# A change to a kernel

A Trainium2 kernel in raw Bass. Each change is traced through the code before it is run; then its result is given, and at the end why.

## The inputs

From the reference program:

~~~python
kernel_name = 'mk_xattn_ffn_d2_seqx_r4_72fc23'
~~~

The reference program's inputs, by name, type and shape:

~~~text
x: float32 [4, 512, 256]
ctx_1024: float32 [4, 512, 256]
L0_xattn_Wq: float32 [256, 256]
L0_xattn_bq: float32 [256]
L0_xattn_Wk: float32 [256, 256]
L0_xattn_bk: float32 [256]
L0_xattn_Wv: float32 [256, 256]
L0_xattn_bv: float32 [256]
L0_xattn_Wo: float32 [256, 256]
L0_xattn_bo: float32 [256]
L0_ffn_W_up: float32 [1024, 256]
L0_ffn_W_down: float32 [256, 1024]
L0_ffn_W_q: float32 [512, 256]
L0_ffn_keys: float32 [4, 64, 2, 64]
L0_ffn_down_embed: float32 [1024, 256]
L0_ffn_up_embed: float32 [1024, 256]
L1_xattn_Wq: float32 [256, 256]
L1_xattn_Wk: float32 [256, 256]
L1_xattn_Wv: float32 [256, 256]
L1_ffn_ln_gamma: float32 [256]
L1_ffn_ln_beta: float32 [256]
L1_ffn_gate_w: float32 [8, 256]
L1_ffn_w1: float32 [8, 512, 256]
L1_ffn_w2: float32 [8, 256, 512]
~~~

## The kernel

This version passes the check below. Parts that the changes do not touch are left out, as marked.

~~~python
from collections import Counter, namedtuple
from contextlib import ExitStack
import numpy as np
import concourse.bass as bass
from concourse import mybir
ALU = mybir.AluOpType
ACT = mybir.ActivationFunctionType
AX = mybir.AxisListType.X
F32 = mybir.dt.float32
F32R = mybir.dt.float32r
F16 = mybir.dt.float16
U32 = mybir.dt.uint32
P = 128
B, T, D = 4, 512, 256
# ... lines 15 to 17 left out
NG = H // HG
NU = NG * TT
# ... lines 20 to 27 left out
LASTU = B * NU
# ... lines 29 to 34 left out
FC = FF // P
NE = 1024
EC = NE // P
RH, NK, RD = 4, 64, 64
NX = NE // NK
YK = NK // 2
DELTA = 2.0 ** -22
NTL = B * TT
FRONT, YBANK = 6, 7
RING, KEEP = 3, (3, 3, 2, 3)
ME, MF = 8, 512
MC = MF // P
EPS = 1e-5
SEED, NEWTON = 0x5F3759DF, 3
NTOK = B * T
CAP = NTOK
NTILE = (2 * NTOK - ME) // P + ME
XROWS = ME * CAP + NTILE * P
XW = D + ME + 2
EW = 4 * MC * D
TAB = {"expert": (0, ME), "upto": (ME, (ME - 1) * ME), "tile": (ME + (ME - 1) * ME, NTILE)}
TAB["row"] = (sum(TAB["tile"]), 1)
TAB["base"] = (sum(TAB["row"]), ME)
TAB["token"] = (sum(TAB["base"]), B * TT)
NTAB = sum(TAB["token"])
def shape_constants():
    k = np.arange(T)
    rows = np.zeros((NB + 1, 2, T), np.float32)
    for c in range(TT):
        here = (k // P == c)
        rows[2 * c, 0] = np.where(here, -1, 0)
        rows[2 * c + 1, 0] = np.where(here, k - P * c, 0)
        rows[2 * c, 1] = np.where(here, 0, np.abs(k - P * c))
        rows[2 * c + 1, 1] = np.sign(k // P - c)
    rows[NB, 0] = 1
    i = np.arange(P)
    sel = np.zeros((2 * NK, 2, NX, YK), np.float32)
    for j in range(2):
        for y in range(YK):
            sel[YK * j + y, j, :, y] = 1
        for x in range(NX):
            sel[NK + x, j, x, :] = 1
    low = np.stack([(i % HALF) // DH == part for part in (1, 2)], 1).astype(np.float32)
    e = np.arange(ME)
    tab = np.zeros((P, NTAB), np.float32)
    def put(name, value):
        at, n = TAB[name]
        tab[:, at:at + n] = value
    put("expert", e)
    put("upto", (e[None, :] <= e[:-1, None]).reshape(-1))
    put("tile", np.arange(NTILE))
    put("row", i[:, None])
    put("base", CAP * e)
    put("token", P * np.arange(B * TT)[None, :] + i[:, None])
    return {
        "c_tab": tab, "c_before": (i[:, None] < i[None, :]).astype(np.float16),
        "c_ident": np.eye(P, dtype=np.float32),
        "c_dist": np.abs(i[:, None] - i[None, :]).astype(np.float32),
        "c_rows": rows, "c_low": low,
        "c_sel": sel.reshape(2 * NK, -1),
    }
Job = namedtuple("Job", "n kind b i by done bank after")
EMPTIED_BY_ACT = ("xt", "v", "on", "gt", "wr", "gb")
# ... lines 98 to 104 stand in the diff
AHEAD_B = {57: ("nx", 0), 58: ("ns", 0), 59: ("ns", 1), 60: ("nt", 0), 61: ("nt", 1), 62: ("nx", 1)}
SPLIT_OUT = (8, 15, 20, 27, 32, 39, 44, 51)
LOAD_RAW = (15, 16, 22, 28, 34, 40)
BUSY = {LASTU + 5: 2, LASTU + 13: 3}
STEPS = (range(-HG, LASTU + 9), range(-HG, LASTU + 18))
PREPARE_1 = {-18: ("k", 0), -17: ("k", 1), -14: ("xt", 0), -13: ("xt", 1), -12: ("q", 0), -11: ("q", 1), -10: ("v", 0), -9: ("v", 1)}
PREPARED = ((None, PREPARE_1, PREPARE, PREPARE), (None, PREPARE_SECOND, PREPARE, PREPARE))
STACKS = (None, 10, 12, 12)
NEXT_CTX = ((2, -9), (-HG, -9))
def attention_jobs():
    n, count, table, at, turn, last = 0, {"a": 0, "d": 0}, [], {}, Counter(), {}
    for L in range(2):
        steps = {}
        def add(U, kind, b, i):
            nonlocal n
            by = "a" if kind in EMPTIED_BY_ACT else "d"
            count[by] += 1
            if L == 0 and U != "first" and U > LASTU:
                banks = LAST
            else:
                banks = AHEAD if L == 0 and U != "first" and U < 0 else EARLY if L and U < 0 else JBANK
            bank = banks[turn[banks] % len(banks)]
            turn[banks] += 1
            job = Job(n, kind, b, i, by, count[by], bank, last.get(bank))
            at[L, kind, b, i] = last[bank] = job
            steps.setdefault(U, []).append(job)
            n += 1
        steps["first"] = []
        scored = 0
        for kind, i in FIRST if L == 0 else ():
            add("first", kind, 0, i)
        for U in STEPS[L]:
            steps.setdefault(U, [])
            extra = []
            for b in range(B):
                prepare = PREPARED[L][b]
                if b and U - NU * b in prepare:
                    extra.append((prepare[U - NU * b][0], b, prepare[U - NU * b][1]))
                late = (FINISH, ROUTE)[L]
                if U - NU * b in late:
                    extra.append((late[U - NU * b][0], b, late[U - NU * b][1]))
            if L == 0 and U in START:
                extra.append((START[U][0], 0, START[U][1]))
            if L == 0 and U in AHEAD_B:
                extra.append((AHEAD_B[U][0], 0, AHEAD_B[U][1]))
# ... lines 150 to 156 stand in the diff
            if U == -1:
                if L == 0:
                    add(U, "v", 0, 0)
                add(U, "m", 0, 0)
                if L == 0:
                    add(U, "v", 0, 1)
            if U == 2:
                add(U, "m", 0, 1)
            if U % 4 == 1 and 1 < U < LASTU - 3:
                add(U, "m", (U + 3) // NU, (U + 3) % NU // 4)
        table.append(steps)
    return table, at, n, count
def front_order():
    order = []
    for s in range(NTL + 3):
        if 0 <= s - 3 < NTL:
            order += [("at", s - 3, 0), ("at", s - 3, 1)]
        if s + 2 < NTL:
            order.append(("sim", s + 2, 0))
        if s % 2 and (s + 3) // 2 < NTL // 2:
            order.append(("xt", (s + 3) // 2, 0))
        if s in (13, 14):
            order.append(("k", 0, s - 13))
        if s == 15:
            order += [("v", 0, 0), ("v", 0, 1), ("cx", 0, 0), ("cx", 0, 1), ("q", 0, 0), ("q", 0, 1)]
        if 2 <= s + 1 < NTL:
            order.append(("T", s + 1, 0))
    return order
def ring_order():
    order = []
    for s in range(NTL + 1):
        if s < NTL:
            order += [("S", s, h) for h in range(RH)]
        if s:
            order.append(("ff", s - 1, 0))
    return order
class Own:
    def __init__(self, eng, sem):
        self.eng, self.sem, self.k = eng, sem, 0
    def __call__(self, ins):
        ins.then_inc(self.sem, 1)
        self.k += 1
    def wait(self):
        self.eng.wait_ge(self.sem, self.k)
def build(nc, a, out):
    ctx = ExitStack()
    with ctx:
        sb = lambda name, shape, dt=F32: ctx.enter_context(nc.sbuf_tensor(name, shape, dt))
        sem = lambda name: ctx.enter_context(nc.semaphore(name))
        rows = nc.dram_tensor("qk_rows", (2, B, 4, 3, P, T), F32, kind="Internal").ap()
        xg = nc.dram_tensor("expert_rows", (XROWS, XW), F32, kind="Internal").ap()
        yg = nc.dram_tensor("expert_out", (2 * NTOK, D), F32, kind="Internal").ap()
        wx = nc.dram_tensor("expert_weights_split", (ME, P, EW), F32, kind="Internal").ap()
        w_first = sb("w_first", [P, 4, KC, D])
        wo = w_first[:, 3]
        wq, wk, wv = [[w_first[:, i], sb(f"w{name}1", [P, KC, D])] for i, name in enumerate("qkv")]
        gw = sb("gw", [P, KC, ME + 1])
        gcol = sb("gcol", [P, 2 * KC])
        gbc = sb("gbc", [P, 2, ME])
        gwb = sb("gwb", [P, KC, ME])
        bqk = sb("bqk", [P, 2, KC])
        bvc = sb("bvc", [P, KC])
        bo_bc = sb("bo_bc", [P, D])
# ... lines 220 to 355 left out
        ps = ctx.enter_context(nc.psum_tensor("ps", [P, 8, 512], F32))
# ... lines 357 to 370 left out
        s_job = sem("job_psum"); s_jd = sem("job_emptied_dve"); s_ja = sem("job_emptied_act")
# ... lines 372 to 405 left out
        def _(sp):
# ... lines 407 to 427 left out
            def load_stacks(L, b, g):
                if b:
                    sp.wait_ge(s_st, 2 * (LASTU * L + NU * (b - 1) + 4 * g + 3) + 2)
# ... lines 431 to 463 left out
            def attention(L):
                for U in STEPS[L]:
                    for b in range(B):
                        u = U - NU * b
# ... lines 468 to 542 left out
        def _(pool):
# ... lines 544 to 648 left out
            for U in range(LASTU):
# ... lines 650 to 669 left out
                e, part = divmod(U - 5, 6)
# ... lines 671 to 721 left out
                pool.sem_inc(s_r2, 1)
            def add_heads(n):
                for i, h in enumerate((2, 0, 1)):
                    pool.wait_ge(s_w4, RH * n + i + 2)
                    if i:
                        pool.wait_ge(s_sum, 3 * n + i)
                    pool.tensor_tensor(weight(n, 3), weight(n, 3), weight(n, h), ALU.add).then_inc(s_sum, 1)
            pool.wait_ge(s_wl, 1)
            for s in range(NTL + 2):
                if s < NTL:
                    pool.wait_ge(s_pm, RH * s + 1)
                if s >= 2:
                    add_heads(s - 2)
                if s < NTL:
                    clamped_pairs(s)
                if s == 4:
                    rstd1_newton(1)
                if s in (10, 13):
                    rstd2_newton(s // 13, s // 13 + 1)
            def load_expert(e, i):
                n = EW // 4
                at_e = (ME - 1 - e) * EW
                pool.dma_start(wexp[:, at_e + i * n:at_e + (i + 1) * n].bitcast(F32), wx[e, :, i * n:(i + 1) * n]).then_inc(s_wx[e], 16)
            def ln3_newton(b):
                half = root[:, 0, 0:2 * TT]
                pool.wait_ge(s_seed, b + 1)
                for i in range(NEWTON):
                    own(pool.tensor_tensor(half, flat(rs3), flat(rs3), ALU.mult))
                    own.wait()
                    own(pool.tensor_tensor(half, half, flat(vv), ALU.mult))
                    own.wait()
                    own(pool.tensor_scalar(half, half, -0.5, 1.5, ALU.mult, ALU.add))
                    own.wait()
                    own(pool.tensor_tensor(flat(rs3), flat(rs3), half, ALU.mult))
                    own.wait()
                pool.sem_inc(s_rs3, 1)
            def norm3(b):
                pool.wait_ge(s_rs3, b + 1)
                if b >= 2:
                    pool.wait_ge(s_sent[b % 2], 16 * 2 * TT)
                for t in range(TT):
                    pool.tensor_scalar(pay[:, b % 2, t, 0:D], x_tok[:, b, t, :], mv3[:, t, 0:1], rs3[:, 0, t:t + 1],
                                       ALU.subtract, ALU.mult).then_inc(s_ln3, 1)
            def send_rows(b, blocks):
                pool.wait_ge(s_ln3, TT * (b + 1))
                pool.wait_ge(s_rows, b + 1)
                pool.wait_ge(s_zero, 64)
                for t in blocks:
                    for s in range(2):
                        pool.indirect_dma_start(xg, bass.IndirectOffsetOnAxis(ap=rowi[:, b, s, t:t + 1], axis=0), pay[:, b % 2, t, :], None,
                                                bounds_check=XROWS - 1, oob_is_err=False).then_inc(s_sent[b % 2], 16)
            norm(1, 1)
            for U in STEPS[1]:
                if U >= 6 and U % 4 == 2 and U - 6 < LASTU - 4:
                    b, g = divmod((U - 6) // 4, NG)
                    cols = slice(64 * g, 64 * g + 64)
                    pool.wait_ge(s_jd, at[1, "ot", b, g].done)
                    pool.tensor_tensor(x_tok[:, b, :, cols], x_tok[:, b, :, cols], on[:, :, cols], ALU.add).then_inc(s_res, 1)
                if U == 2:
                    rstd2_newton(2, 4)
                if U in (7, 23):
                    norm(1, 2 + (U - 7) // NU)
                b, part = divmod(U - 21, NU)
# ... lines 785 to 794 stand in the diff
                    if U == 11:
                        pool.wait_ge(s_rowin, 16 * 2)
                    load_expert((U - 11) // 8, (U - 11) // 2 % 4)
                if U in range(41, 57, 2):
                    if U == 41:
                        pool.wait_ge(s_job, at[1, "v", B - 1, 1].n + 1)
                        pool.wait_ge(s_dw, rows_out(2 * B))
                    load_expert(2 + (U - 41) // 8, (U - 41) // 2 % 4)
            for j in range(NTILE):
                if j == 0:
                    pool.wait_ge(s_tile, 1)
                pool.wait_ge(s_meta, j + 1)
                pool.wait_ge(s_y, j + 1)
                pool.indirect_dma_start(yg, bass.IndirectOffsetOnAxis(ap=dest[:, j:j + 1], axis=0), yo[:, j % 3, :], None,
                                        bounds_check=2 * NTOK - 1, oob_is_err=False).then_inc(s_yo[j % 3], 16)
        @block.scalar
        def _(act):
            for dst, src in ((wk[0][:], kcut(a["wk0"])), (bqk[:, 1, :], a["bk"])):
                act.dma_start(dst, src).then_inc(s_wk, 16)
            for dst, src in ((wq[0][:], kcut(a["wq0"])), (bqk[:, 0, :], a["bq"]), (wv[0][:], kcut(a["wv0"]))):
                act.dma_start(dst, src).then_inc(s_wqk, 16)
            def empty(L, job):
                act.wait_ge(s_job, job.n + 1)
                src = ps[:, job.bank, :]
                if job.kind == "xt":
                    act.copy(xnT[:, job.i, :], src).then_inc(s_ja, 1)
                if job.kind == "on":
                    if L == 0 and job.b == B - 1 and job.i == 0:
                        act.wait_ge(s_top, 2)
                    act.copy(xnT[:, job.i, :], src).then_inc(s_ja, 1)
                if job.kind == "nx":
                    if job.i == 0:
                        act.wait_ge(s_dw, rows_out(B))
                    act.copy(xst[job.i][:, 0].rearrange("p k t -> p (k t)"), src).then_inc(s_bh, 1)
                if job.kind == "nt":
                    act.copy(turned[job.i][:, 0], src).then_inc(s_bh, 1)
                if job.kind == "gt":
                    act.copy(xnT3[:, job.i, :], src).then_inc(s_ja, 1)
                if job.kind == "wr":
                    act.copy(wret[:, 0, job.i, :], src)
                    act.copy(wret_full[:, job.i, :], src).then_inc(s_ja, 1)
                if job.kind == "gb":
                    act.copy(bo_full, src[:, 0:D])
                    act.copy(gbc[:], src[:, D:D + 2 * ME].rearrange("p (i e) -> p i e", i=2)).then_inc(s_ja, 1)
                if job.kind == "v":
                    if L == 0 and job.b == 0 and job.i == 0:
                        act.wait_ge(s_ms, 5)
                    for h in range(2):
                        ins = act.activation(v_aug[:, job.b % 2, 2 * job.i + h, :, 0:DH],
                                             src[:, h * D:(h + 1) * D].rearrange("p (h c) -> p h c", c=DH), ACT.Relu if L else ACT.Copy)
                    ins.then_inc(s_ja, 1)
                if job.kind in "kq":
                    which = int(job.kind == "k")
                    if L or job.b:
                        if L == 0 and job.b == 1 and which:
                            act.wait_ge(s_dk, 64)
                        else:
                            act.wait_ge(s_dw, rows_out(B * L + job.b))
                    dst = hl[:, 2 * which + job.i, 0]
                    if L == 0:
                        if job.kind == "q" and job.b == 0:
                            act.wait_ge(s_conv, 2)
                        act.activation(dst, src, ACT.Identity, bias=bqk[:, which, job.i:job.i + 1]).then_inc(s_hi, 1)
                    else:
                        act.activation(dst, src, ACT.Relu).then_inc(s_hi, 1)
            def attention(L):
# ... lines 861 to 869 left out
                for U in STEPS[L]:
# ... lines 871 to 880 left out
                    if U >= 5 and U % 4 == 1 and U - 5 < LASTU:
                        n = (Ug - 5) // 4
                        act.wait_ge(s_pv, 4 * n + 4)
                        if U > 5:
                            act.wait_ge(s_job, at[L, "ot", (U - 9) // NU, (U - 9) % NU // 4].n + 1)
# ... lines 886 to 901 left out
                    if L == 1 and U >= 30 and U % NU == 14 and U < 30 + LASTU:
                        act.wait_ge(s_gm, (U - 30) // NU + 1)
                        act.activation(ee[:], lg2[:], ACT.Exp).then_inc(s_ge, 1)
                    for half in range(2):
# ... lines 906 to 911 left out
                        if half == 0:
                            for job in table[L][U]:
                                if job.kind in ("xt", "k", "q", "v", "on", "gt", "wr", "gb", "nx", "nt"):
# ... lines 915 to 1070 left out
        def _(pe):
# ... lines 1072 to 1082 left out
            def extra(L, job, part):
# ... lines 1084 to 1087 left out
                if job.kind in ("xt", "on", "gt") and part == 0:
                    src = {"xt": xn, "on": on, "gt": x_tok[:, b]}[job.kind]
                    if job.kind == "on":
                        pe.wait_ge(s_jd, at[L, "ot", b, NG - 1].done)
                    for t in range(TT):
                        if job.kind == "xt" and i == 0:
                            pe.wait_ge(s_ln if b else s_ln0, TT * ((B - 1) * L + b - 1 if b else L) + t + 1)
                        if job.kind == "gt" and i == 0 and t == 0:
# ... lines 1096 to 1098 left out
                if job.kind == "gl" and part == 0:
                    pe.wait_ge(s_ja, at[1, "gt", b, 1].done)
# ... lines 1101 to 1138 left out
                if job.kind == "rk" and part == 0:
# ... lines 1140 to 1163 left out
            def score(L, job):
                v, i = divmod(job.i, 4)
# ... lines 1166 to 1174 left out
            def scores_by_key(L, U, half):
                b, u = divmod(U, NU)
                g, c = divmod(u, TT)
# ... lines 1178 to 1187 left out
            def values(L, U):
                b, u = divmod(U, NU)
                g, c = divmod(u, TT)
# ... lines 1191 to 1214 left out
            def turn_max(L, job):
                bank_free(job)
                pe.wait_ge(s_jd, at[L, "s", job.b, 16 * job.i + 15].done)
                n = NG * (B * L + job.b) + job.i
                pe.transpose(ps[0:HG * TT, job.bank, 0:P], negmax[:, n % 2, :], ident[:]).then_inc(s_job, 1)
            def first_pairs(kind):
                which, src = (1, ctxT[:, 0]) if kind == "k" else (0, xnT)
                for e in range(2):
                    for k in range(KC):
                        ins = pe.matmul(ps[:, 2 + 2 * (kind == "q") + e, :], wfirst[:, which, k, e, :], src[:, k, :], start=(k == 0), stop=(k == KC - 1))
                    ins.then_inc(s_fps, 1)
            def attention(L):
                if L == 0:
                    pe.wait_ge(s_ms, 3)
                    keep_busy(6)
                    pe.wait_ge(s_wk, 16 * 2)
                else:
                    pe.wait_ge(s_u, RH * NTL)
                    pe.wait_ge(s_pm, RH * NTL)
                    pe.wait_ge(s_fs, NTL)
                if L == 0:
                    pe.wait_ge(s_ctx[0], 16)
                    pe.wait_ge(s_wf, 1)
                    first_pairs("k")
                    pe.wait_ge(s_ci, 16 * NCI)
                for job in table[L]["first"]:
                    if job.kind == "k" and job.i == 1:
                        pe.wait_ge(s_conv, 2)
                        pe.wait_ge(s_wqk, 16 * 3)
                        pe.wait_ge(s_ja, at[0, "xt", 0, 1].done)
                        first_pairs("q")
                    for part in range(2):
                        extra(L, job, part)
                if L:
                    pe.wait_ge(s_rowin, 16 * 2)
                for U in STEPS[L]:
                    if L and U == 0:
                        for bank in EARLY[2:]:
                            emptied_by(last_ahead(1, bank))
                    if L and U in BUSY:
                        keep_busy(BUSY[U])
                    if L == 0 and U == LASTU + 1:
                        pe.wait_ge(s_e, 2 * LASTU)
                        pe.wait_ge(s_sel, 2)
                        logits(0, 0)
                        logits(0, 1)
                    if L == 0 and U == LASTU + 4:
                        for bank in (0, 1):
                            emptied_by(max(job for job in at.values() if job.n < at[0, "ot", B - 1, NG - 1].n and job.bank == bank))
                        hidden(0)
                        logits(0, 2)
                        logits(0, 3)
                    if L == 0 and U == 0:
                        for bank in AHEAD[3:]:
                            emptied_by(last_ahead(0, bank))
                    jobs = table[L][U]
                    around = [job for job in jobs if L == 0 and U == -1 and job.kind == "v"]
                    scores = [job for job in jobs if job.kind == "s"]
                    extras = [job for job in jobs if job not in around and job.kind in ("xt", "k", "q", "v", "on", "wo", "gt", "gl", "rk", "wr", "gb", "nx", "ns", "nt")]
                    keys = 0 <= U < LASTU
                    if keys:
                        scores_by_key(L, U, 0)
                    if L and U == 0:
# ... lines 1278 to 1291 stand in the diff
                    for job in around[0:1]:
                        for part in range(2):
                            extra(L, job, part)
                    if 1 <= U <= LASTU:
                        values(L, U - 1)
                    for job in jobs:
                        if job.kind == "ot":
                            turn_out(L, job)
                        if job.kind == "m":
                            turn_max(L, job)
                    if L and U == -1:
                        finish_tile(NTL - 1)
                    for job in around[1:2]:
                        for part in range(2):
                            extra(L, job, part)
            def front_free(item):
                n = front[item]
                if n:
                    pe.wait_ge(s_fe, n)
                    kind, m, _ = order6[n - 1]
                    if kind == "xt":
                        pe.wait_ge(*x_split(m))
                    if kind == "T":
                        pe.wait_ge(*t_split(m))
                    if kind in "kq":
                        pe.wait_ge(s_pre, {"k": 1, "q": 3}[kind] + order6[n - 1][2])
            def pair_free(item):
                i = pairs[item]
                if i >= 2:
                    kind, m, h = order4[i - 2]
                    pe.wait_ge(*((s_fs, m + 1) if kind == "ff" else (s_pm, RH * m + h + 1)))
                return ps[:, 2 + 2 * (i % 2):4 + 2 * (i % 2), :]
            def turn_norm(p):
                front_free(("xt", p, 0))
                pe.wait_ge(s_n1, 2 * p + 2)
                for k in range(KC):
                    for i in range(2):
                        ins = pe.transpose(ps[:, FRONT, k * 2 * P + i * P:k * 2 * P + (i + 1) * P], xnb[:, i, k * P:(k + 1) * P], ident[:])
                ins.then_inc(s_front, 1)
            def similarity(n):
                front_free(("sim", n, 0))
                pe.wait_ge(*x_split(n // 2))
                tok = slice((n % 2) * P, (n % 2 + 1) * P)
                for k in range(KC):
                    ins = products(ps[:, FRONT, :], lambda i: xst[n // 2 % 4][:, i, k, tok], lambda j: wret[:, j, k, :], k == 0, k == KC - 1)
                ins.then_inc(s_front, 1)
            def turn_sim(n):
                front_free(("T", n, 0))
                pe.wait_ge(s_fe, front["sim", n, 0] + 1)
                for h in range(RH):
                    ins = pe.transpose(ps[:, FRONT, h * P:(h + 1) * P], simcat[n % 2][:, 2 * NK * h:2 * NK * (h + 1)], ident[:])
                ins.then_inc(s_front, 1)
            def hidden(n):
                pe.wait_ge(s_wl, 1)
                pe.wait_ge(*x_split(n // 2))
                if n:
                    pe.wait_ge(s_u, RH * n)
                tok = slice((n % 2) * P, (n % 2 + 1) * P)
                for j in range(2):
                    for k in range(KC):
                        ins = products(ps[:, j, :], lambda i: xst[n // 2 % 4][:, i, k, tok], lambda i: downs[i][:, k, 512 * j:512 * (j + 1)],
                                       k == 0, k == KC - 1)
                ins.then_inc(s_hd, 1)
            def logits(n, h):
# ... lines 1356 to 1369 left out
                for c in cs:
                    if c % 4 == 0:
                        pe.wait_ge(s_fe, front["at", n, c // 4] + 1)
                    ins = pe.matmul(ps[:, YBANK, (n % 2) * D:(n % 2 + 1) * D], accT[:, c * P:(c + 1) * P], wup_e[:, c, :],
                                    start=False, stop=True, skip_group_check=True)
                    if c == EC - 1:
                        ins.then_inc(s_yu, 1)
            def ff_up(g):
                dst = pair_free(("ff", g, 0))
                pe.wait_ge(s_wl2, 1)
                for r in range(4):
                    f = 4 * (g % 2) + r
                    for k in range(KC):
                        ins = products(dst[:, r // 2, 2 * P * (r % 2):2 * P * (r % 2 + 1)], lambda i: ff1s[i][:, k, f * P:(f + 1) * P],
                                       lambda j: xst[g // 2 % 4][:, j, k, :], k == 0, k == KC - 1)
                ins.then_inc(s_f, 1)
            def ff_down(g, i):
                if i == 0:
                    pe.wait_ge(s_fs, g + 1)
                if g % 2 == 0 and i == 0 and g:
                    pe.wait_ge(s_x2, g // 2)
                for r in range(2 * i, 2 * i + 2):
                    f = 4 * (g % 2) + r
                    for t in range(2):
                        ins = pe.matmul(ps[:, YBANK, t * D:(t + 1) * D], ffh[g % 2][:, 2 * P * r + P * t:2 * P * r + P * (t + 1)], wff2[:, f, :],
                                        start=(f == 0 and t == 0), stop=True, skip_group_check=True)
                if i:
                    ins.then_inc(s_fd, 1)
            attention(0)
            pe.wait_ge(s_late, 16 * 8)
            def finish_part(n, part):
                if part < 2:
                    turn_weights(n, part)
                    ff_down(n, part)
                if part == 2:
                    add_experts(n, range(EC))
            def finish_tile(n):
                for part in range(3):
                    finish_part(n, part)
            def first_projection(kind, i):
                front_free((kind, 0, i))
                w, src = (wk, ctxT[:, 0]) if kind == "k" else (wq, xnT)
                if kind == "k" and i == 0:
                    pe.wait_ge(s_ctx[0], 16 * 3)
                if kind == "q" and i == 0:
                    pe.wait_ge(s_fe, front["cx", 0, 1] + 1)
                for k in range(KC):
                    ins = pe.matmul(ps[:, FRONT, :], w[1][:, k, i * P:(i + 1) * P], src[:, k, :], start=(k == 0), stop=(k == KC - 1))
                ins.then_inc(s_front, 1)
            def first_values(i):
                front_free(("v", 0, i))
                for h in range(2):
                    t = 2 * i + h
                    for k in range(KC):
                        ins = pe.matmul(ps[:, FRONT, h * D:(h + 1) * D], ctxT[:, 0, k, t * P:(t + 1) * P], wv[1][:, k, :], start=(k == 0), stop=(k == KC - 1))
                ins.then_inc(s_front, 1)
            def first_xt(i):
                front_free(("cx", 0, i))
                pe.wait_ge(s_cn, 2 * i + 2)
                for k in range(KC):
                    for t in range(2):
                        ins = pe.transpose(ps[:, FRONT, k * 2 * P + t * P:k * 2 * P + (t + 1) * P], xnb[:, t, k * P:(k + 1) * P], ident[:])
                ins.then_inc(s_front, 1)
# ... lines 1433 to 1441 stand in the diff
                    turn_weights(y, 1)
                    ff_down(y, 1)
                    add_experts(y, range(0, 3))
                if s == 15:
                    first_values(0)
                if s:
                    logits(s, 2)
                if s == 0:
                    pe.wait_ge(s_jd, at[0, "wo", B - 1, 1].done)
                if s + 2 < NTL:
                    similarity(s + 2)
                if s == 15:
                    first_values(1)
                if y >= 0:
                    add_experts(y, range(3, 6))
                if s:
                    logits(s, 3)
                if s % 2 and (s + 3) // 2 < NTL // 2:
                    turn_norm((s + 3) // 2)
                if s in (13, 14):
                    first_projection("k", s - 13)
                if s == 15:
                    first_xt(0)
                if y >= 0:
                    add_experts(y, range(6, EC))
                if s == 15:
                    first_xt(1)
                if s:
                    ff_up(s - 1)
                if 2 <= s + 1 < NTL:
                    turn_sim(s + 1)
                if s == 15:
                    first_projection("q", 0)
                    first_projection("q", 1)
            ff_up(NTL - 1)
            finish_tile(NTL - 3)
            attention(1)
            keep_busy(14)
            def turn_tile(j):
                pe.wait_ge(s_xr[j % 3], 16 * (j // 3 + 1))
                if j >= 2:
                    pe.wait_ge(s_xl, j - 1)
                for k in range(KC):
                    ins = pe.transpose(ps[:, j % 2, k * P:(k + 1) * P], xr[:, j % 3, k * P:(k + 1) * P], ident[:])
                ins.then_inc(s_t1, 1)
            def up(j, w):
                if j < ME:
                    pe.wait_ge(s_wx[j], 16 if j >= 4 else 64)
                pe.wait_ge(s_xl, j + 1)
                if j >= 2:
                    pe.wait_ge(s_gelu, j - 1)
                for k in range(KC):
                    ins = products(ps[:, 2 + j % 2, :], lambda i: xhl[:, j % 2, i, k * P:(k + 1) * P],
                                   lambda i: wexp[:, bass.ds(w + (i * KC + k) * MF, MF)], k == 0, k == KC - 1)
                ins.then_inc(s_up, 1)
            def turn_gelu(j):
                pe.wait_ge(s_gelu, j + 1)
                if j >= 2:
                    pe.wait_ge(s_gl, j - 1)
                for f in range(MC):
                    ins = pe.transpose(ps[:, 4 + j % 2, f * P:(f + 1) * P], gg[:, j % 2, f * P:(f + 1) * P], ident[:])
                ins.then_inc(s_t2, 1)
            def down(j, w):
# ... lines 1505 to 1526 left out
        def _(dve):
# ... lines 1528 to 1556 left out
            def empty(L, job):
# ... lines 1558 to 1560 left out
                if job.kind == "s":
                    v, r = divmod(i, 4)
# ... lines 1563 to 1599 left out
                if job.kind == "gl":
                    gate_logits(job, src)
                if job.kind == "rk":
# ... lines 1603 to 1607 left out
                    dve.tensor_tensor(dst, src, dst, ALU.add).then_inc(s_jd, 1)
            def attention(L):
                if L == 0:
                    batch_stats(1)
                    first_pairs("k")
                    batch_stats(2)
                for job in table[L]["first"]:
                    if job.kind == "k" and job.i == 1:
                        first_pairs("q")
                    if job.by == "d":
                        empty(L, job)
                for U in STEPS[L]:
                    for job in table[L][U]:
                        if job.by == "d":
                            empty(L, job)
                    if L and U == -1:
                        pair_rest(NTL // 2 - 2)
                        pair_sum(NTL // 2 - 1)
                    if L and U == 0:
                        pair_rest(NTL // 2 - 1)
                    if L and U == 1:
                        rstd2_seed(2, 4)
                    if L == 0 and U == -1:
                        batch_stats(3)
                        root_seed(rstd[:, 1:B, :].rearrange("p b t -> p (b t)"), mv[:, 1:B, :, 1], root[:, 0, TT:B * TT]).then_inc(s_lnv, 1)
                    b, part = divmod(U - 26, NU)
                    if L == 0 and 0 <= b < 3 and part in (0, 1):
                        if part == 0:
                            dve.wait_ge(s_jd, at[0, "wo", b, 1].done)
                        stats(TT * b, x_tok[:, b], range(2 * part, 2 * part + 2))
                        if part:
                            moments(TT * b, mv1[:, TT * b:TT * (b + 1)])
                    if L == 0 and U == 50:
                        own_wait(root_seed(rstd1[:, 0:TT], mv1[:, 0:TT, 1], root[:, 0, 0:TT]))
                    if L == 0 and 51 <= U < 51 + NEWTON:
                        own_wait(root_round(rstd1[:, 0:TT]))
                    if L == 0 and U in (54, 57):
                        norm1_first((U - 54) // 3)
                    if L == 0 and U in (59, 61):
                        top8((U - 59) // 2)
                    if L == 0 and U == LASTU:
                        root_seed(rstd1[:, TT:3 * TT], mv1[:, TT:3 * TT, 1], root[:, 0, 0:2 * TT]).then_inc(s_v1, 1)
                    if L == 0 and U == LASTU + 1:
                        dve.wait_ge(s_wh, 1)
                        dve.tensor_tensor(downs[1], wdown_e[:], downs[0].bitcast(F32), ALU.subtract).then_inc(s_wl, 1)
                    if L == 0 and U == LASTU + 4:
                        mask(0, 0)
                        mask(0, 1)
                        times_hidden(0, 0)
                        mask(0, 2)
                        times_hidden(0, 1)
                        norms8(0)
                        mask(0, 3)
                        times_hidden(0, 2)
                        times_hidden(0, 3)
                    b, part = divmod(U - 19, NU)
                    if L == 1 and 0 <= b < B:
                        if part in (0, 1):
                            dve.wait_ge(s_res, NG * (b + 1))
                            stats(0, x_tok[:, b], range(2 * part, 2 * part + 2))
                        if part == 1:
                            ln3_variance(b)
                        if part == 2:
# ... lines 1671 to 1683 stand in the diff
                dve.wait_ge(s_fb, 16 * 2)
                dve.wait_ge(s_crow, 2 - which)
                if kind == "q":
                    dve.wait_ge(s_conv, 3)
                for e in range(2):
                    n = 2 * (1 - which) + e
                    dve.wait_ge(s_fpl, n + 1)
                    for s in range(2):
                        r = slice(HALF * s, HALF * s + BROW)
                        dve.scalar_tensor_tensor(out=(sk if which else sq)[r, e, :], in0=ps[r, 2 + n, :], scalar=bfirst[r, which, 0, e:e + 1],
                                                 in1=first_high[r, n, :].bitcast(F32), op0=ALU.add, op1=ALU.subtract).then_inc(s_fp, 1)
            def norm1_first(p):
                dve.wait_ge(s_job, at[0, "xt", B - 1, 1].n + 1)
                dve.wait_ge(s_jd, at[0, "wo", 0, 1].done)
                for t in range(2 * p, 2 * p + 2):
                    dve.tensor_scalar(xnb_first[p][:, t % 2, :], x_tok[:, 0, t, :], mv1[:, t, 0:1], rstd1[:, t:t + 1], ALU.subtract, ALU.mult).then_inc(s_n1, 1)
            def top8(n):
                r = n % RING
                if n >= 2:
                    dve.wait_ge(s_cl, n - 1)
                dve.wait_ge(*(s_jd, at[0, "ns", 0, n].done) if n < 2 else (s_fe, front["sim", n, 0] + 1))
                sim = simcat[n % 2].rearrange("p (h s k) -> p h s k", h=RH, s=2)
                for h in range(RH):
                    for s in range(2):
                        own(dve.max(sxy[:, r, h, s, :], sim[:, h, 1 - s]))
                own.wait()
                own(dve.tensor_tensor(s64[:, n % 2], sxy[:, r, :, 0, :].unsqueeze(3).broadcast_to([P, RH, 8, 8]),
                                      sxy[:, r, :, 1, :].unsqueeze(2).broadcast_to([P, RH, 8, 8]), ALU.add))
                own(dve.tensor_reduce(mag[:], sxy[:, r].rearrange("p h s j -> p h (s j)"), AX, ALU.add, apply_absolute_value=True))
                for h in range(RH):
                    own(dve.max_index(ix8[:, h, :], sxy[:, r, h, 0, :], sim[:, h, 1]))
                own.wait()
                for h in range(RH):
                    own(dve.max(v8[:, r, h, :], s64[:, n % 2, h].rearrange("p i j -> p (i j)")))
                own(dve.tensor_scalar(ixg[:, r], ix8[:], float(NX), None, ALU.is_ge))
                both = sxy[:, r].rearrange("p h s j -> p (h s) j")
                own(dve.tensor_tensor(ex[:, r, 0:2 * RH, :], both, both[:, :, 0:1].broadcast_to([P, 2 * RH, 8]), ALU.subtract))
                own.wait()
                chosen = s64[:, n % 2].rearrange("p h i j -> p h (i j)")
                own(dve.tensor_tensor(chosen, chosen, v8[:, r, :, 7:8].broadcast_to([P, RH, 64]), ALU.is_ge))
                own(dve.scalar_tensor_tensor(out=thr[:, r], in0=mag[:], scalar=-DELTA, in1=v8[:, r, :, 7], op0=ALU.mult, op1=ALU.add))
                own(dve.tensor_scalar(negm[:, r], v8[:, r, :, 0], -1.0, None, ALU.mult))
                own(dve.tensor_tensor(ex[:, r, 2 * RH:3 * RH, :], v8[:, r], v8[:, r, :, 0:1].broadcast_to([P, RH, 8]), ALU.subtract))
                own.wait()
                dve.sem_inc(s_top, 1)
            def first_weights(which):
                w = (wq, wk)[which][0]
                for k in range(KC):
                    for e in range(2):
                        own(dve.tensor_copy(wfirst[:, which, k, e, :].rearrange("p (s i c) -> p s i c", s=2, i=4),
                                            w[:, k, :].rearrange("p (s c e) -> p s c e", s=2, e=NPAIR)[:, :, :, e].unsqueeze(2).broadcast_to([P, 2, 4, DH])))
                own.wait()
            def batch_stats(b):
                dve.wait_ge(s_x[b], 16)
                stats(TT * b, x_tok[:, b], range(TT))
                moments(TT * b, mv[:, b])
            def first_norm():
                dve.wait_ge(s_rstd, 1)
                for t in range(TT):
                    dve.tensor_scalar(xn[:, t, :], x_tok[:, 0, t, :], mv[:, 0, t, 0:1], rstd[:, 0, t:t + 1],
                                      ALU.subtract, ALU.mult).then_inc(s_ln0, 1)
            def ln3_variance(b):
                if b:
# ... lines 1747 to 1774 left out
            def gate_index(b):
                for t in range(TT):
                    own(dve.max_index(mi8[:, t, :], mx8[:, t, :], lg[:, t, :]))
                own.wait()
                own(dve.tensor_copy(two_e[:], mi8[:, :, 0:2].rearrange("p t i -> p i t")))
            def gate_pick(b):
                own.wait()
                for i in range(2):
                    own(dve.tensor_tensor(pick[:, i], per_e(col("expert")), per_t(two_e[:, i, :]), ALU.is_equal))
                if b >= 2:
                    dve.wait_ge(s_sent[b % 2], 16 * 2 * TT)
                own(dve.tensor_copy(pay[:, b % 2, :, D + ME + 1], two_e[:, 0, :]))
                own(dve.tensor_copy(pay[:, b % 2, :, D + ME], col("token")[:, TT * b:TT * (b + 1)]))
                own.wait()
                dve.tensor_tensor(pick16[:], pick[:, 0], pick[:, 1], ALU.add).then_inc(s_pick, 1)
# ... lines 1790 to 1807 left out
            def tile_tables():
                per_tile = lambda v, n: v.unsqueeze(1).broadcast_to([P, NTILE, n])
                per_e = lambda v, n: v.unsqueeze(2).broadcast_to([P, NTILE, n])
                dve.wait_ge(s_jd, at[1, "rk", B - 1, 0].done)
# ... lines 1812 to 1867 left out
                dve.scalar_tensor_tensor(out=w, in0=pair_of(("S", n, h)), scalar=thr[:, n % RING, h:h + 1], in1=w, op0=ALU.is_ge, op1=ALU.mult).then_inc(s_pm, 1)
# ... lines 1869 to 2030 left out
~~~

## The check

Each version is built for the chip and then run in the instruction-level simulator with its race detector on. The run must end, and the outputs must be finite and agree with the reference within bounds. A version can fail by a data race, a semaphore race, a deadlock, NaN or inf, wrong values, a read of memory that it has not written, or a refusal by the build. The simulator fills memory that was never written with NaN and refuses most reads of bytes that still belong to an earlier tile.

## Change 1, to the kernel above

~~~diff
--- before.py
+++ after.py
@@ -98,7 +98,7 @@
 PREPARE = {-22: ("xt", 0), -21: ("xt", 1), -20: ("k", 0), -17: ("k", 1), -16: ("q", 0), -15: ("q", 1), -13: ("v", 0), -12: ("v", 1)}
 PREPARE_SECOND = {-16: ("k", 0), -15: ("k", 1), -14: ("xt", 0), -13: ("xt", 1), -12: ("q", 0), -11: ("q", 1), -10: ("v", 0), -9: ("v", 1)}
 FINISH = {21: ("on", 0), 22: ("on", 1), 23: ("wo", 0), 24: ("wo", 1)}
-ROUTE = {25: ("gt", 0), 26: ("gt", 1), 27: ("gl", 0), 31: ("rk", 0)}
+ROUTE = {25: ("gt", 0), 26: ("gt", 1), 27: ("gl", 0), 29: ("rk", 0)}
 FIRST = (("xt", 0), ("xt", 1), ("k", 0), ("k", 1), ("q", 0))
 START = {-3: ("q", 1), 8: ("wr", 0), 9: ("wr", 1), 13: ("gb", 0)}
 MORE = {0: 6, 1: 6, 2: 6, 3: 5, 4: 5, 5: 5, 6: 5, 7: 5, 8: 5}
@@ -150,7 +150,8 @@
             more = MORE.get(U, 4)
             scores = [("s", n // (4 * NU), n % (4 * NU)) for n in range(scored, min(scored + more, 4 * LASTU))]
             scored += more
-            for kind, b, i in scores[:2] + extra + scores[2:]:
+            cut = len(scores) - 2 if more > 4 else 2
+            for kind, b, i in scores[:cut] + extra + scores[cut:]:
                 add(U, kind, b, i)
             if U >= 6 and U % 4 == 2 and U - 6 < LASTU:
                 add(U, "ot", (U - 6) // NU, (U - 6) % NU // 4)
@@ -785,10 +786,10 @@
                 if 0 <= b < B - 1 and part == 0:
                     ln3_newton(b)
                     norm3(b)
-                b, part = divmod(U - 33, NU)
+                b, part = divmod(U - 31, NU)
                 if 0 <= b < B - 1 and part < TT:
                     send_rows(b, (part,))
-                if b == B - 1:
+                if b == B - 1 and part == 0:
                     norm3(b)
                     send_rows(b, range(TT))
                 if U in range(11, 27, 2):
@@ -1278,14 +1279,15 @@
                         pe.wait_ge(s_x2, NTL // 2)
                     for job in scores[0:1]:
                         score(L, job)
-                    for job in scores[1:2]:
+                    cut = len(scores) - 2 if L == 0 and U in MORE else 2
+                    for job in scores[1:cut]:
                         score(L, job)
                     for job in extras:
                         extra(L, job, 0)
                         extra(L, job, 1)
                     if keys:
                         scores_by_key(L, U, 1)
-                    for job in scores[2:]:
+                    for job in scores[cut:]:
                         score(L, job)
                     if L and U < 0:
                         finish_part(NTL - 2, U + HG)
@@ -1433,9 +1435,9 @@
             for s in range(NTL):
                 y = s - 3
                 if s:
+                    hidden(s)
                     logits(s, 0)
                     logits(s, 1)
-                    hidden(s)
                 if y >= 0:
                     turn_weights(y, 0)
                     ff_down(y, 0)
@@ -1671,13 +1673,10 @@
                             ln3_root(b)
                         if part == 9:
                             gate_top(b)
+                            gate_index(b)
+                            gate_pick(b)
                         if part == 10:
-                            gate_index(b)
-                        if part == 11:
-                            gate_pick(b)
-                        if part == 12:
                             gate_weights(b)
-                        if part == 13:
                             place_rows(b)
             def first_pairs(kind):
                 which = int(kind == "k")
~~~

### Trace

1. The hunks in order.
- `ROUTE`: `rk` moves from offset 31 to 29 in layer 1.
- `attention_jobs`: the extras now sit before the last two scores when `more > 4`. This alters `job.n`, banks and the done counts.
- Pool: `send_rows` goes from `U - 33` to `U - 31`, with a `part == 0` guard for the last batch.
- PE attention: `cut` is set only for `L == 0 and U in MORE`. It alters issue order, and through it the order of `s_job` increments.
- PE ring: `hidden(s)` goes before `logits(s, 0)` and `logits(s, 1)`; banks 0 and 1 and the pair banks.
- DVE: `gate_index` and `gate_pick` move to part 9, `gate_weights` and `place_rows` to part 10.

2. Constants used. `cols = slice(64 * g, 64 * g + 64)` over D = 256 gives NG = 4. With TT = 4, NU = 16 and LASTU = 64. `finish_part(NTL - 2, U + HG)` for U < 0 covers parts 0 to 2 and beyond, so HG = 4 is taken, and `STEPS[1]` is range(-4, 82).

3. `ROUTE` with the DVE hunk. For batch b, `divmod(U - 19, NU)` puts part 9 at U = 28 + 16b, so `gate_pick` raises `s_pick` at relative step 28. `rk` is emptied at relative step 29, at the head of the DVE loop (`for job in table[L][U]: if job.by == "d": empty(L, job)`). Part 10 then runs weights and placement at step 29, after that empty. Could DVE empty `rk` before it makes the pick? No: 28 precedes 29 in its own program. Before the change it was pick at 30, `rk` at 31, weights at 31, place at 32, the same relative order. `gate_pick` begins with `own.wait()`, so the copy into `two_e` is complete before it is read. `gate_top` is left out, so whether its tail is awaited before `gate_index` cannot be settled here.

4. Pool hunk. The last batch: U - 31 = 48 at U = 79, with 80 and 81 giving parts 1 and 2. Would `norm3(3)` run three times? The added `part == 0` closes that. For b < 3, `send_rows` has waits on `s_ln3`, `s_rows` and `s_zero`, so an earlier position only waits longer. `norm3(b)` for b >= 2 waits `s_sent[b % 2]` at 128; batch 2 normalises after batch 0's sends are issued at U = 31 to 34, and batch 3 at 79 after batch 1's at 47 to 50. No circle shows in the printed lines.

5. Ring hunk. `hidden(n)` waits `s_u` at RH * n, that is all four multiplies of tile n-1. Those need `logits(n-1, 0..3)`, all issued in trip s-1 (for s = 1, in the attention at LASTU+1 and LASTU+4). So the wait can be met. At s = 15 the demand is 60, again from tile 14. The logits still follow in head order, so the pair order is unchanged. This place closes.

6. Job order in layer 0. At U = 0, `more` = 6, giving six scores. Table: `cut` = 4, so s0 s1 s2 s3, extras, s4 s5. PE: `L == 0 and U in MORE` holds, `len(scores) - 2` = 4, so s0, then `scores[1:4]`, extras, then `scores[4:]`. They agree. At U = 3, `more` = 5 and both cuts are 3. At U = 8, `MORE[8]` = 5 and the extra `wr` sits at index 3 in both. At U = 20, both cuts are 2.

7. Job order in layer 1. The table line is `cut = len(scores) - 2 if more > 4 else 2`, and `more = MORE.get(U, 4)` has no layer test. So at L = 1, U = 0..8, `cut` is 4 for U = 0, 1, 2 and 3 for U = 3 to 8. PE takes 2 there, since `L == 0` fails. Does this matter? Only if extras fall on those steps, since scores alone keep their order.

8. Extras at L = 1, U = 0..8. `PREPARED[1][1]` is `PREPARE_SECOND`, with keys -16 to -9. `U - NU * b` with b = 1 gives U = 0: `("k", 0)`, U = 1: `("k", 1)`, U = 2 and 3: `xt`, up to U = 7: `("v", 1)`. Each of the eight steps has one extra, so the mismatch is live.

9. The run at L = 1, U = 0, base N. Table numbers: s0 = N, s1 = N+1, s2 = N+2, s3 = N+3, k = N+4, s4 = N+5, s5 = N+6. PE issues s0, s1, k, s2, s3, s4, s5. Jobs signal `s_job` by one each, as `turn_max` shows with `.then_inc(s_job, 1)`, and the consumer convention is `wait_ge(s_job, job.n + 1)`. After s0, s1 and k the count is N+3. DVE's wait for s2 is N+3, so k's completion meets it while s2 has not run. DVE then reads s2's bank while PE is still to write it or is writing it. The body of the DVE wait is in left-out lines, but the ACT version `act.wait_ge(s_job, job.n + 1)` and the single shared counter leave that as its form. The Trainium skill's PSUM page says a TensorE write and a VectorE read on one bank and quadrant collide with an error, and colliding reads return wrong data.

10. Could something else order them? `bank_free(job)` guards the PE against the previous occupant only, not the reader against the wrong producer. All increments of `s_job` come from PE in its program order, so the fault is not a wait met by unordered engines; it is a wait satisfied by the wrong job.

11. Could it stop instead? k's bank predecessor depends on the length of `JBANK`, which is left out. With three banks, index 4 follows index 1, s1, already issued: PE goes on and the race appears. With two banks, k follows s2, which PE has not issued: PE waits for DVE to empty s2, and DVE waits N+3 while the count stands at N+2. That would be a deadlock. `AHEAD[3:]` being the banks that must be emptied before the key scores start at L = 0, U = 0 suggests the first three are kept for jobs, and so three banks.

12. Forecast. Steps 3 to 6 show no fault in the printed lines. The table and the PE disagree for eight steps of layer 1, certain on every schedule. The likely first report is DVE reading a score bank against PE's write; a hang is the alternative if the rotation has only two banks.

Verdict before the run: it fails with a data race (chance of passing: 3 in 100).

### Result

The version failed with a data race.

~~~text
PsumBankConflict: PSUM bank conflict (core 0): DVE READ(ps) and the earlier PE WRITE(ps) both use PSUM bank 7, partitions 0-31, and nothing orders them: the earlier instruction is PE instruction #2502 and engine DVE is only synchronized with PE instructions through #2499.
Prior Instruction I-8154 :  PE Matmult wait:S[job_emptied_dve]>=318 out=[dt.float32@ps_set+3584:[[4096, 128], [1, 512]]] in=[dt.float32r@sk_set+1024:[[4096, 48], [1, 512]], dt.float32r@sq_set+1152:[[4096, 48], [1, 128]]] start_tensor_calc=True stop_tensor_calc=True tile_size=(64, 128) tile_position=(0, 0)  update:S[job_psum]++1
Current Instruction I-16173 : DVE TensorReduce wait:S[job_psum]>=365 out=[dt.float32@negmax_set+17:[[32, 128], [1, 1]]] in=[dt.float32@ps_set+3584:[[4096, 128], [1, 512]]] op=AluOpType.max axis=AxisListType.X negate=True  update:S[job_emptied_dve]++1
~~~

## Trying a fix

Step 9 found it: with N = 362 in layer 1, DVE's `S[job_psum]>=365` is s2's wait, met by k while PE #2502 still writes bank 7. The table's `cut` needs the PE's layer test; this keeps layer 0's new order.

~~~diff
--- before.py
+++ after.py
@@ -151,5 +151,5 @@
             scores = [("s", n // (4 * NU), n % (4 * NU)) for n in range(scored, min(scored + more, 4 * LASTU))]
             scored += more
-            cut = len(scores) - 2 if more > 4 else 2
+            cut = len(scores) - 2 if L == 0 and more > 4 else 2
             for kind, b, i in scores[:cut] + extra + scores[cut:]:
                 add(U, kind, b, i)
~~~

In layer 1 both sides now take two scores, the extras, then the rest, which is the order that passed before; in layer 0 both keep the later extras. No count changes. The risk is a second fault behind the first: `gate_index` now directly follows `gate_top`, and `gate_weights` runs at step 29 while ACT's `s_ge` increment comes at its step 30. DVE has emptied step 29's jobs by then, so a circle is unlikely. Chance of passing: 82 in 100.

The patched version passed the check.

The run confirms that the table and the PE agree again and that no second fault showed; the patched version was not run on a chip. The patch cures the fault and adds no wait. "No count changes" holds only for the number of jobs: at step 0 of layer 1 `k` moves in the table from N+4 to N+2 and s2 from N+2 to N+3, so DVE's wait for s2 rises from 365 to 366, and that renumbering is the cure. The patch gives up the table's later place for the extras in steps 0 to 7 of layer 1, which the PE never followed. Dropping `L == 0 and` from the PE's `cut` is another place to mend. That `gate_weights` depends on `s_ge` was a guess at left-out lines, and the routing hunks were not tested alone.

## Why change 1 failed

The deciding rule is the code's own: `wait_ge(s_job, job.n + 1)` is sound only if the PE issues jobs in table order, because one counter serves them all. Before the change the table and the PE both split the scores at 2 in each layer. A chip would be harmed: the reduce can run before or during the matmul, and such an overlap raises a collision and returns wrong data (not run).

The trace in hindsight. The forecast was right. Step 9 decided it, with steps 7 and 8 showing that the mismatch is live. Step 9 rested on the left-out DVE wait, which the message confirms. Step 11 guessed the length of `JBANK`; the result rules out the hang as the first failure but does not give that length. The trace named no second fault; the reordered ring, the routing steps and the Pool sends stay in the patched version, which passed.

To carry over. When a change reorders jobs that share one counting semaphore, compare the table's order with the producer's issue order in every layer and step, including the condition on each side that chooses the split.
